# A change to a kernel

A Trainium2 kernel in raw Bass. Each change is traced through the code before it is run; then its result is given, and at the end why.

## The inputs

The reference program's inputs, by name, type and shape:

~~~text
x: float32 [2, 2048, 512]
itok_B_0_15: int32 [2]
itok_B_0_7: int32 [2]
L0_cond_down_W: float32 [128, 512]
L0_cond_down_b: float32 [128]
L0_cond_up_W: float32 [512, 128]
L0_cond_up_b: float32 [512]
L0_cond_expert_W: float32 [16, 128, 128]
L0_cond_expert_b: float32 [16, 128]
L0_cond_domain_emb: float32 [16, 128]
L0_cond_ln_gamma: float32 [512]
L0_cond_ln_beta: float32 [512]
L1_cond_Wi: float32 [8, 512, 2048]
L1_cond_bi: float32 [8, 2048]
L1_cond_Wo: float32 [8, 2048, 512]
L1_cond_bo: float32 [8, 512]
L1_cond_gamma: float32 [8, 512]
L1_cond_beta: float32 [8, 512]
~~~

## The kernel

This version passes the check below. Parts that the changes do not touch are left out, as marked.

~~~python
from contextlib import ExitStack
import concourse.bass as bass
from concourse import mybir
ALU = mybir.AluOpType
ACT = mybir.ActivationFunctionType
F32 = mybir.dt.float32
F32R = mybir.dt.float32r
I32 = mybir.dt.int32
P = 128
BATCH, SEQ, D = 2, 2048, 512
A = 128
FF = 2048
E0, E1 = 16, 8
EPS0, EPS1 = 1e-5, 1e-12
TOK = 512
SUB = TOK // P
KD = D // P
CH = FF // P
BLK = 32
TILES = BATCH * SEQ // TOK
PER_BATCH = SEQ // TOK
WI_AHEAD, WO_AHEAD = 4, 2
WI_RING, WO_RING, H_RING = 4, 4, 4
UP_AT, NORM_AT, TURN_AT, SPLIT_AT = (4, 6, 8, 10), (5, 7, 9, 11), (6, 8, 10, 12), (7, 9, 11, 13)
WARM = (14, 1, 12, 6)
EARLY = 4
LATE = 4
def adapter_ffn(nc, xT_d, x_d, ids_d, down_d, upW_d, exp_d, vec0_d, w_d, bi_d, vec1_d, out_d):
    with ExitStack() as ctx:
        def sb(name, shape, dt=F32):
            return ctx.enter_context(nc.sbuf_tensor(name, shape, dt))
        def sem(name):
            return ctx.enter_context(nc.semaphore(name))
# ... lines 34 to 36 left out
        x1t = [sb(f"x1t{i}", [P, 2, KD, TOK], F32R) for i in range(2)]
        rows = sb("rows", [P, 2, SUB, D])
        h = sb("h", [P, H_RING, 2, TOK], F32R)
        xt_raw = sb("xt_raw", [P, KD, TOK])
        xt = sb("xt", [P, 2, 2, TOK], F32R)
        hid = sb("hid", [P, 2, TOK], F32R)
        down_w = sb("down_w", [P, 2, KD, A], F32R)
        up_w = sb("up_w", [P, 2, D], F32R)
        exp_w = sb("exp_w", [P, 2, A], F32R)
        exp_b = sb("exp_b", [P, 2, P], F32R)
        fold_w = sb("fold_w", [P, BATCH, 2, D], F32R)
        bi_now = sb("bi_now", [P, 2, CH])
        down_raw = sb("down_raw", [P, D + 1])
        up_raw = rows[:, 1, 0, :]
        exp_raw = sb("exp_raw", [P, BATCH, A + 2])
        exp_off = down_raw[:, 0:A]
        ident = sb("ident", [P, P])
        up_b = sb("up_b", [P, BATCH, D])
# ... lines 55 to 59 left out
        ids_all = sb("ids_all", [P, BATCH], I32)
        valid = sb("valid", [P, 3, BATCH])
# ... lines 62 to 70 left out
        ps_h = ctx.enter_context(nc.psum_tensor("ps_h", [P, 2, TOK], F32))
        acc = ctx.enter_context(nc.psum_tensor("acc", [P, SUB, D], F32))
        ps0 = ctx.enter_context(nc.psum_tensor("ps0", [P, 2, TOK], F32))
        def xt_part(u, k):
            return x1t[1][:, :, k, :] if isinstance(u, int) and u == 0 else xt[:, k % 2, :, :]
        def hidden_bank(t, c):
            return acc[:, c - 2, :] if isinstance(t, int) and t == 0 and c in (2, 3) else ps_h[:, c % 2, :]
        ids_landed = sem("ids_landed")
        valid_ready, pool_step = sem("valid_ready"), sem("pool_step")
        ids_all_landed = sem("ids_all_landed")
        down_landed, up_landed, up_b_landed = sem("down_landed"), sem("up_landed"), sem("up_b_landed")
        exp_landed = [sem(f"exp_landed{b}") for b in range(BATCH)]
# ... lines 83 to 85 left out
        xt_first = [sem(f"xt_first{k}") for k in range(KD)]
        xt_landed = sem("xt_landed")
# ... lines 88 to 90 left out
        idx_ready = sem("idx_ready")
        setup_step = sem("setup_step")
        const_ready = sem("const_ready")
        down_w_hi, down_w_ready = sem("down_w_hi"), sem("down_w_ready")
        up_w_hi, up_w_ready = sem("up_w_hi"), sem("up_w_ready")
        exp_w_ready, exp_b_ready = sem("exp_w_ready"), sem("exp_b_ready")
        fold_done, fold_hi, fold_split = sem("fold_done"), sem("fold_hi"), sem("fold_split")
# ... lines 98 to 103 left out
        xt_hi, xt_split = sem("xt_hi"), sem("xt_split")
        down_done = sem("down_done")
        up_done, turned = sem("up_done"), sem("turned")
        hid_hi, hid_split = sem("hid_hi"), sem("hid_split")
        bi_now_ready = sem("bi_now_ready")
        rows_seen, turned_seen = sem("rows_seen"), sem("turned_seen")
        xb_ready = sem("xb_ready")
# ... lines 111 to 120 left out
        x1t_hi, x1t_split = sem("x1t_hi"), sem("x1t_split")
        res_ready = sem("res_ready")
        def wait(eng, s, value):
            if not isinstance(value, int) or value > 0:
                eng.wait_ge(s, value)
        def ahead(t, bt, bu, c):
            return (t, bt, c) if c < CH else (t + 1, bu, c - CH)
        def for_tiles(eng, tile):
            tile(0, 0, 0, 0)
            with eng.Fori(0, (TILES - 2) // 2) as i:
                tile(2 * i + 1, 1, i // 2, (i + 1) // 2)
                tile(2 * i + 2, 0, (i + 1) // 2, (i + 1) // 2)
            tile(TILES - 1, (TILES - 1) % 2, BATCH - 1, None)
        block = ctx.enter_context(nc.Block())
        @block.sync
        def _(sp):
            sp.dma_start(ids[:, 0:2, :], ids_d.rearrange("p (i b) -> p i b", b=BATCH)).then_inc(ids_landed, 16)
            sp.dma_start(ids_all[:, :], ids_d[:, 0:BATCH].to_broadcast([P, BATCH])).then_inc(ids_all_landed, 16)
            sp.dma_start(up_raw, upW_d).then_inc(up_landed, 16)
            sp.wait_ge(idx_ready, 2)
            def load_exp(b):
                e = sp.value_load(idx[0:1, 0, b:b + 1], min_val=0, max_val=E0 - 1)
                sp.dma_start(exp_raw[:, b, :], exp_d[e, :, :]).then_inc(exp_landed[b], 16)
            load_exp(0)
            for s in range(SUB):
                sp.dma_start(rows[:, 0, s, :], x_d[0, s, :, :]).then_inc(rows_landed[s], 16)
                if s == 0:
                    sp.dma_start(up_b[:, 1:2, :], vec0_d[:, 0:1, :].to_broadcast([P, 1, D])).then_inc(up_b_landed, 16)
            e1 = [sp.value_load(idx[0:1, 1, b:b + 1], min_val=0, max_val=E1 - 1) for b in range(BATCH)]
            def load_w(b, c):
                sp.dma_start(w_raw[:, c, :, :], w_d[e1[b], c, :, :, :]).then_inc(w_landed[c], 16)
            def load_ffn(b):
                sp.dma_start(bi[:, b, :], bi_d[e1[b], :, :]).then_inc(bi_landed[b], 16)
                sp.dma_start(vec1[:, b, :, :], vec1_d[e1[b], :, :, :].to_broadcast([P, 3, D])).then_inc(ffn_landed[b], 16)
            load_w(0, 0)
            sp.dma_start(vec0[:, :, :], vec0_d[:, 1:3, :].to_broadcast([P, 2, D])).then_inc(vec0_landed, 16)
            load_w(0, 1)
            load_w(0, 2)
# ... lines 159 to 170 left out
            def load_xt(u):
                sp.wait_ge(xt_split, KD * u)
                sp.dma_start(xt_raw[:, :, :], xT_d[u, :, :, :]).then_inc(xt_landed, 16)
            def store_y(t, s, parity):
                if t < TILES - 1:
                    sp.wait_ge(y_ready, SUB * t + s + 1)
                elif s < SUB - 1:
                    sp.wait_ge(y_added, s + 1)
                else:
                    sp.wait_ge(y_ready, SUB * t + 1)
                sp.dma_start(out_d[t, s, :, :], rows[:, parity, s, :]).then_inc(y_stored[s], 16)
            def load_rows(u, s, parity):
                sp.wait_ge(y_stored[s], 16 * (u - 1))
                sp.dma_start(rows[:, parity, s, :], x_d[u, s, :, :]).then_inc(rows_landed[s], 16)
            def turn(t, parity, xt_too):
                if xt_too:
                    load_xt(t + 2)
                store_y(t - 1, 0, 1 - parity)
                for s in range(1, SUB):
                    store_y(t - 1, s, 1 - parity)
                    load_rows(t + 1, s - 1, 1 - parity)
                load_rows(t + 1, SUB - 1, 1 - parity)
# ... lines 193 to 207 left out
        def _(pool):
# ... lines 209 to 213 left out
            def wi_rest(t, c):
                pool.wait_ge(wi_hi, CH * t + c + 1)
                slot = wi[:, c % WI_RING, :, :, :]
                pool.tensor_tensor(slot[:, 1], w_raw[:, c, 0, :].rearrange("p (k i) -> p k i", k=KD),
                                   slot[:, 0].bitcast(F32), ALU.subtract).then_inc(wi_lo, 1)
            def wo_rest(t, c):
                pool.wait_ge(wo_hi, CH * t + c + 1)
                slot = wo[:, c % WO_RING, :, :]
                pool.tensor_tensor(slot[:, 1], w_raw[:, c, 1, :], slot[:, 0].bitcast(F32),
                                   ALU.subtract).then_inc(wo_lo, 1)
            def inverse_root(blk, t, s):
                pool.wait_ge(var_ready[blk], SUB * t + s + 1)
                pool.tensor_tensor(rstd[blk][:, s:s + 1], var[blk][:, s:s + 1], neghalf[:, :],
                                   ALU.pow).then_inc(rstd_ready[blk], 1)
            def add_up_bias(u, bu, s, parity):
                pool.wait_ge(rows_landed[s], 16 * (u + 1))
                pool.sem_inc(rows_seen, 1)
                r = rows[:, parity, s, :]
                pool.tensor_tensor(r, r, up_b[:, bu, :], ALU.add).then_inc(xb_ready, 1)
            def add_out_bias(u, bu, s, parity):
                pool.wait_ge(turned, SUB * u + s + 1)
                pool.sem_inc(turned_seen, 1)
                r = rows[:, parity, s, :]
                pool.tensor_tensor(r, r, vec1[:, bu, 0, :], ALU.add).then_inc(res_ready, 1)
            def times_gamma(s):
                pool.wait_ge(act_centered, s + 1)
                r = rows[:, 1, s, :]
                pool.tensor_tensor(r, r, vec1[:, BATCH - 1, 1, :], ALU.mult).then_inc(times_gamma_done, 1)
            def add_beta(s, scaled, count):
                pool.wait_ge(scaled, count)
                r = rows[:, 1, s, :]
                pool.tensor_tensor(r, r, vec1[:, BATCH - 1, 2, :], ALU.add).then_inc(y_added, 1)
            steps = [0]
            def step(ins):
                steps[0] += 1
                ins.then_inc(pool_step, 1)
                pool.wait_ge(pool_step, steps[0])
            pool.wait_ge(down_w_hi, 1)
            pool.tensor_tensor(down_w[:, 1, :, :], down_raw[:, 0:D].rearrange("p (k i) -> p k i", k=KD),
                               down_w[:, 0, :, :].bitcast(F32), ALU.subtract).then_inc(down_w_ready, 1)
            pool.wait_ge(valid_ready, 1)
            pool.wait_ge(down_w_ready, 1)
            step(pool.tensor_scalar(exp_off[:, :], ident[:, :], valid[:, 1, 0:1], None, ALU.mult))
            pool.wait_ge(exp_landed[0], 16)
            w = exp_raw[:, 0, 0:A]
            step(pool.tensor_scalar(w, w, valid[:, 0, 0:1], None, ALU.mult))
            step(pool.tensor_tensor(w, w, exp_off[:, :], ALU.add))
            step(pool.tensor_copy(exp_w[:, 0, :], w))
            pool.tensor_tensor(exp_w[:, 1, :], w, exp_w[:, 0, :].bitcast(F32), ALU.subtract).then_inc(exp_w_ready, 1)
            pool.wait_ge(up_b_landed, 16)
            for s in range(SUB):
                add_up_bias(0, 1, s, 0)
            inverse_root(0, 0, 0)
            inverse_root(0, 0, 1)
            wi_rest(0, 0)
            wi_rest(0, 1)
            inverse_root(0, 0, 2)
            inverse_root(0, 0, 3)
            wi_rest(0, 2)
            wi_rest(0, 3)
            wo_rest(0, 0)
            wo_rest(0, 1)
# ... lines 276 to 278 left out
            def tile(t, parity, bt, bu):
                more = bu is not None
                for c in range(CH):
                    if more or c + WI_AHEAD < CH:
                        wi_rest(*ahead(t, bt, bu, c + WI_AHEAD)[::2])
                    if c in (1, 2, 3, 4) and not (isinstance(t, int) and t == 0):
                        inverse_root(1, t - 1, c - 1)
                    if more and c in NORM_AT:
                        inverse_root(0, t + 1, NORM_AT.index(c))
                    if more or c + WO_AHEAD < CH:
                        wo_rest(*ahead(t, bt, bu, c + WO_AHEAD)[::2])
                    if c == 3 and isinstance(t, int) and t == 0:
                        pool.wait_ge(up_b_ready, 1)
                    if more and c in (3, 4, 5, 6):
                        add_up_bias(t + 1, bu, c - 3, 1 - parity)
                    if more and c in SPLIT_AT:
                        add_out_bias(t + 1, bu, SPLIT_AT.index(c), 1 - parity)
                    if isinstance(t, int) and t == 0 and c == CH - 1:
                        pool.wait_ge(up_b_ready, 2)
                        pool.wait_ge(ffn_landed[1], 16)
# ... lines 299 to 309 left out
        @block.scalar
        def _(act):
            act.dma_start(down_raw[:, :], down_d).then_inc(down_landed, 16)
            for k in range(KD):
                act.dma_start(xt_raw[:, k, :], xT_d[0, :, k, :]).then_inc(xt_first[k], 16)
            act.wait_ge(const_ready, 2)
            act.activation(warm[:, :], neghalf[:, :], ACT.Gelu)
            def xt_round(u, k):
                if isinstance(u, int) and u == 0:
                    act.wait_ge(xt_first[k], 16)
                else:
                    act.wait_ge(xt_landed, 16 * u)
                    act.wait_ge(down_done, KD * u + k - 1)
                act.activation(xt_part(u, k)[:, 0], xt_raw[:, k, :], ACT.Copy).then_inc(xt_hi, 1)
            def hidden(u):
                act.wait_ge(down_done, KD * (u + 1))
                act.activation(hid[:, 0, :], ps0[:, 0, :], ACT.Gelu, bias=down_raw[:, D:D + 1])
                act.activation(ps0[:, 0, :], ps0[:, 0, :], ACT.Gelu, bias=down_raw[:, D:D + 1]).then_inc(hid_hi, 1)
            def fold_round(b):
                act.wait_ge(fold_done, b + 1)
                act.activation(fold_w[:, b, 0, :], ps0[:, 1, :], ACT.Copy).then_inc(fold_hi, 1)
            def x1t_round(u, s, parity):
                act.wait_ge(turned, SUB * u + s + 1)
                act.activation(x1t[parity][:, 0, :, s * P:(s + 1) * P],
                               ps0[:, s % 2, :].rearrange("p (k i) -> p k i", k=KD), ACT.Copy).then_inc(x1t_hi, 1)
            def wi_round(t, bt, c):
                act.wait_ge(w_landed[c], 16 * (bt + 1))
                wait(act, mm1_done, CH * t + c - WI_RING + 1)
                act.activation(wi[:, c % WI_RING, 0, :, :],
                               w_raw[:, c, 0, :].rearrange("p (k i) -> p k i", k=KD), ACT.Copy).then_inc(wi_hi, 1)
            def wo_round(t, bt, c):
                act.wait_ge(w_landed[c], 16 * (bt + 1))
                wait(act, mm2_done, SUB * (CH * t + c - WO_RING + 1))
                act.activation(wo[:, c % WO_RING, 0, :], w_raw[:, c, 1, :], ACT.Copy).then_inc(wo_hi, 1)
            def gelu(t, c, parity):
                if c == 0:
                    act.wait_ge(bi_now_ready, t + 1)
                act.wait_ge(mm1_done, CH * t + c + 1)
                bias = bi_now[:, parity, c:c + 1]
                bank = hidden_bank(t, c)
                act.activation(h[:, c % H_RING, 0, :], bank, ACT.Gelu, bias=bias)
                act.activation(bank, bank, ACT.Gelu, bias=bias).then_inc(gelu_done, 1)
            for k in range(KD):
                xt_round(0, k)
            act.wait_ge(up_landed, 16)
            act.activation(up_w[:, 0, :], up_raw, ACT.Copy).then_inc(up_w_hi, 1)
            act.wait_ge(down_landed, 16)
            hidden(0)
            fold_round(0)
            wi_round(0, 0, 0)
            wi_round(0, 0, 1)
            x1t_round(0, 0, 0)
            x1t_round(0, 1, 0)
            for c in range(2, WI_AHEAD):
                wi_round(0, 0, c)
            for c in range(WO_AHEAD):
                wo_round(0, 0, c)
            x1t_round(0, 2, 0)
            x1t_round(0, 3, 0)
            for c in range(EARLY):
                gelu(0, c, 0)
            def tile(t, parity, bt, bu):
                more = bu is not None
                for c in range(CH):
                    if more and c in SPLIT_AT:
                        x1t_round(t + 1, SPLIT_AT.index(c), 1 - parity)
                    if more and c in (0, 1):
                        xt_round(t + 1, 2 * c)
                        xt_round(t + 1, 2 * c + 1)
                    if more or c + WI_AHEAD < CH:
                        wi_round(*ahead(t, bt, bu, c + WI_AHEAD))
                    if more or c + WO_AHEAD < CH:
                        wo_round(*ahead(t, bt, bu, c + WO_AHEAD))
                    if isinstance(t, int) and t == 0 and c + 2 < EARLY:
                        pass
                    elif c + 2 < CH:
                        gelu(t, c + 2, parity)
                    elif more:
                        gelu(t + 1, c + 2 - CH, 1 - parity)
                    if more and c == 1:
                        hidden(t + 1)
                    if isinstance(t, int) and t == 0 and c == 3:
                        fold_round(1)
            for_tiles(act, tile)
            def center(s):
                act.wait_ge(negmean_ready, s + 1)
                r = rows[:, 1, s, :]
                act.activation(r, r, ACT.Identity, bias=negmean[:, s:s + 1]).then_inc(act_centered, 1)
            def scale(s, count):
                act.wait_ge(times_gamma_done, count)
                act.wait_ge(rstd_ready[1], SUB * (TILES - 1) + s + 1)
                r = rows[:, 1, s, :]
                act.activation(r, r, ACT.Identity, scale=rstd[1][:, s:s + 1]).then_inc(act_scaled, 1)
# ... lines 403 to 408 left out
        def _(dve):
            steps = [0]
            def step(ins):
                steps[0] += 1
                ins.then_inc(setup_step, 1)
                dve.wait_ge(setup_step, steps[0])
            dve.wait_ge(ids_landed, 16)
            dve.tensor_scalar(idx[:, 0, :], ids[:, 0, :], 0.0, float(E0 - 1), ALU.max, ALU.min).then_inc(idx_ready, 1)
            step(dve.tensor_scalar(ids[:, 2, :], ids[:, 1, :], 0.0, float(E1), ALU.is_lt, ALU.mult))
            step(dve.tensor_tensor(ids[:, 3, :], ids[:, 1, :], ids[:, 2, :], ALU.add))
            dve.tensor_scalar(idx[:, 1, :], ids[:, 3, :], 0.0, float(E1 - 1), ALU.max, ALU.min).then_inc(idx_ready, 1)
            def split(dst_hi, dst_lo, src):
                step(dve.tensor_copy(dst_hi, src))
                step(dve.tensor_tensor(dst_lo, src, dst_hi.bitcast(F32), ALU.subtract))
            def chunks(a, n=KD):
                return a.rearrange("p (k i) -> p k i", k=n)
            def xt_rest(u, k):
                dve.wait_ge(xt_hi, KD * u + k + 1)
                part = xt_part(u, k)
                dve.tensor_tensor(part[:, 1], xt_raw[:, k, :], part[:, 0].bitcast(F32),
                                  ALU.subtract).then_inc(xt_split, 1)
            def hid_rest(u):
                dve.wait_ge(hid_hi, u + 1)
                dve.tensor_tensor(hid[:, 1, :], ps0[:, 0, :], hid[:, 0, :].bitcast(F32),
                                  ALU.subtract).then_inc(hid_split, 1)
            def fold_rest(b):
                dve.wait_ge(fold_hi, b + 1)
                dve.tensor_tensor(fold_w[:, b, 1, :], ps0[:, 1, :], fold_w[:, b, 0, :].bitcast(F32),
                                  ALU.subtract).then_inc(fold_split, 1)
            def up_bias(b, bank):
                dve.wait_ge(bias_done, b + 1)
                dve.tensor_tensor(up_b[:, b, :], bank, up_b[:, 1, :], ALU.add).then_inc(up_b_ready, 1)
            def normalize(blk, t, subs, part, row, gamma, beta, eps, done):
                for s in subs:
                    dve.wait_ge(sum_ready[blk], SUB * t + s + 1)
                    dve.bn_stats(stats[blk][:, s, :], part(s)).then_inc(stats_ready[blk], 1)
                for s in subs:
                    dve.wait_ge(stats_ready[blk], SUB * t + s + 1)
                    dve.sem_inc(stats_seen[blk], 1)
                    dve.bn_aggr(mv[blk][:, s, :], stats[blk][:, s, :]).then_inc(mv_ready[blk], 1)
                for s in subs:
                    dve.wait_ge(mv_ready[blk], SUB * t + s + 1)
                    dve.tensor_scalar(var[blk][:, s:s + 1], mv[blk][:, s, 1:2], eps, None,
                                      ALU.add).then_inc(var_ready[blk], 1)
                for s in subs:
                    dve.scalar_tensor_tensor(out=part(s), in0=part(s), scalar=mv[blk][:, s, 0:1], in1=gamma,
# ... lines 455 to 461 left out
            def adapter_sum(u, s, parity, bank):
                r = rows[:, parity, s, :]
                dve.wait_ge(up_done, SUB * u + s + 1)
                dve.wait_ge(xb_ready, SUB * u + s + 1)
                dve.tensor_tensor(bank, bank, r, ALU.add).then_inc(sum_ready[0], 1)
            def adapter_rows(u, subs, parity, bank):
                normalize(0, u, subs, bank, lambda s: rows[:, parity, s, :], g0, be0, EPS0, x1_ready)
            def turn_blocks(u, s, parity):
                dve.wait_ge(x1_ready, SUB * u + s + 1)
                for q in range(P // BLK):
                    for g in range(P // BLK):
                        src = chunks(rows[q * BLK:(q + 1) * BLK, parity, s, :])[:, :, g * BLK:(g + 1) * BLK]
                        dst = chunks(ps0[g * BLK:(g + 1) * BLK, s % 2, :])[:, :, q * BLK:(q + 1) * BLK]
                        last = dve.transpose(dst, src)
                last.then_inc(turned, 1)
            def x1t_rest(u, s, parity):
                dve.wait_ge(x1t_hi, SUB * u + s + 1)
                part = x1t[parity][:, :, :, s * P:(s + 1) * P]
                dve.tensor_tensor(part[:, 1], chunks(ps0[:, s % 2, :]), part[:, 0].bitcast(F32),
                                  ALU.subtract).then_inc(x1t_split, 1)
            def h_rest(t, c):
                dve.wait_ge(gelu_done, CH * t + c + 1)
                dve.tensor_tensor(h[:, c % H_RING, 1, :], hidden_bank(t, c), h[:, c % H_RING, 0, :].bitcast(F32),
                                  ALU.subtract).then_inc(h_split, 1)
# ... lines 486 to 493 left out
            def out_rows(t, bt, subs, parity):
                row = lambda s: rows[:, parity, s, :]
                normalize(1, t, subs, row, row, vec1[:, bt, 1, :], vec1[:, bt, 2, :],
                          EPS1, y_ready)
# ... lines 498 to 505 left out
            def end_shared(t, s, parity):
                dve.wait_ge(act_centered, s + 1)
                dve.wait_ge(rstd_ready[1], SUB * t + s + 1)
                r = rows[:, parity, s, :]
                dve.scalar_tensor_tensor(out=r, in0=r, scalar=rstd[1][:, s:s + 1], in1=vec1[:, BATCH - 1, 1, :],
                                         op0=ALU.mult, op1=ALU.mult).then_inc(dve_scaled, 1)
            def expert_matrix(b):
                step(dve.tensor_scalar(exp_off[:, :], ident[:, :], valid[:, 1, b:b + 1], None, ALU.mult))
                dve.wait_ge(exp_landed[b], 16)
                w = exp_raw[:, b, 0:A]
                step(dve.scalar_tensor_tensor(out=w, in0=w, scalar=valid[:, 0, b:b + 1], in1=exp_off[:, :],
                                              op0=ALU.mult, op1=ALU.add))
                step(dve.tensor_copy(exp_w[:, 0, :], w))
                dve.tensor_tensor(exp_w[:, 1, :], w, exp_w[:, 0, :].bitcast(F32), ALU.subtract).then_inc(exp_w_ready, 1)
            def expert_bias(b):
                dve.wait_ge(exp_landed[b], 16)
                step(dve.tensor_tensor(hid_b[:, :], exp_raw[:, b, A:A + 1], valid[:, 0, b:b + 1], ALU.mult))
                step(dve.tensor_tensor(hid_b[:, :], hid_b[:, :], exp_raw[:, b, A + 1:A + 2], ALU.add))
                wide = hid_b[:, :].to_broadcast([P, P])
                step(dve.tensor_copy(exp_b[:, 0, :], wide))
                dve.tensor_tensor(exp_b[:, 1, :], wide, exp_b[:, 0, :].bitcast(F32), ALU.subtract).then_inc(exp_b_ready, 1)
            dve.wait_ge(ids_all_landed, 16)
            step(dve.tensor_scalar(valid[:, 0, :], ids_all[:, :], 0.0, None, ALU.is_ge))
            step(dve.tensor_scalar(valid[:, 1, :], ids_all[:, :], float(E0), None, ALU.is_lt))
            step(dve.tensor_tensor(valid[:, 0, :], valid[:, 0, :], valid[:, 1, :], ALU.mult))
            dve.tensor_scalar(valid[:, 1, :], valid[:, 0, :], -1.0, 1.0, ALU.mult, ALU.add).then_inc(valid_ready, 1)
            dve.wait_ge(down_landed, 16)
            dve.tensor_copy(down_w[:, 0, :, :], chunks(down_raw[:, 0:D])).then_inc(down_w_hi, 1)
            for k in range(KD):
                xt_rest(0, k)
            dve.wait_ge(up_w_hi, 1)
            dve.tensor_tensor(up_w[:, 1, :], up_raw, up_w[:, 0, :].bitcast(F32), ALU.subtract).then_inc(up_w_ready, 1)
            dve.wait_ge(valid_ready, 1)
            expert_bias(0)
            hid_rest(0)
            fold_rest(0)
            def acc_part(s):
                return acc[:, s, :]
            adapter_sum(0, 0, 0, acc_part(0))
            adapter_sum(0, 1, 0, acc_part(1))
# ... lines 546 to 551 left out
            adapter_rows(0, (2, 3), 0, acc_part)
            x1t_rest(0, 2, 0)
            x1t_rest(0, 3, 0)
            dve.wait_ge(bi_landed[0], 16)
            dve.tensor_copy(bi_now[:, 0, :], bi[:, 0, :]).then_inc(bi_now_ready, 1)
            for c in range(EARLY):
                h_rest(0, c)
            up_bias(0, ps0[:, 1, :])
            def tile(t, parity, bt, bu):
                more = bu is not None
                for c in range(CH):
                    if more and c in (0, 1):
                        xt_rest(t + 1, 2 * c)
                        xt_rest(t + 1, 2 * c + 1)
                    if more and c == 0:
                        dve.tensor_copy(bi_now[:, 1 - parity, :], bi[:, bu, :]).then_inc(bi_now_ready, 1)
                    if more and c == 2:
                        hid_rest(t + 1)
                    if c == 2 and isinstance(t, int) and t == 0:
                        dve.wait_ge(exp_w_ready, 1)
                        dve.wait_ge(fold_done, 1)
                        expert_matrix(1)
                        expert_bias(1)
                    if c == 4 and isinstance(t, int) and t == 0:
                        fold_rest(1)
                    if c == 5 and isinstance(t, int) and t == 0:
                        up_bias(1, ps0[:, 1, :])
                    if c in (1, 2, 3, 4) and not (isinstance(t, int) and t == 0):
                        out_rows(t - 1, (t - 1) // PER_BATCH, (c - 1,), 1 - parity)
                    if c == 9 and isinstance(t, int) and t == 0:
                        dve.wait_ge(bi_landed[1], 16)
                        for b in range(BATCH):
                            dve.wait_ge(ffn_landed[b], 16)
                    if more and c in SPLIT_AT:
                        x1t_rest(t + 1, SPLIT_AT.index(c), 1 - parity)
                    if more and c in NORM_AT:
                        s = NORM_AT.index(c)
                        adapter_sum(t + 1, s, 1 - parity, ps0[:, s % 2, :])
                        adapter_rows(t + 1, (s,), 1 - parity, lambda s: ps0[:, s % 2, :])
                    if more and c in TURN_AT:
                        turn_blocks(t + 1, TURN_AT.index(c), 1 - parity)
                    if isinstance(t, int) and t == 0 and c + 2 < EARLY:
                        pass
                    elif more or c + 2 < CH:
                        h_rest(*ahead(t, bt, bu, c + 2)[::2])
                for s in range(SUB):
                    take_acc(t, s, parity)
                    if not more and s < SUB - 1:
                        if s == 2:
                            end_shared(t, 1, parity)
                        start_shared(t, s, parity)
                    elif not more:
                        out_rows(t, BATCH - 1, (s,), parity)
            for_tiles(dve, tile)
        @block.tensor
        def _(pe):
            def three(out, left, right, start, stop):
                pe.matmul(out, left[0], right[0], start=start, stop=False)
                pe.matmul(out, left[0], right[1], start=False, stop=False)
                return pe.matmul(out, left[1], right[0], start=False, stop=stop)
            def up_products(bank, c, parity, a, b):
                for k in range(KD):
                    last = three(bank[:, a:b], [wi[:, c % WI_RING, i, k, :] for i in (0, 1)],
                                 [x1t[parity][:, i, k, a:b] for i in (0, 1)], k == 0, k == KD - 1)
                return last
            def up_layer(t, c, parity):
                n = CH * t + c
                pe.wait_ge(wi_lo, n + 1)
                if c == 0:
                    pe.wait_ge(x1t_split, SUB * (t + 1))
                wait(pe, h_split, n - 1)
                up_products(ps_h[:, c % 2, :], c, parity, 0, TOK).then_inc(mm1_done, 1)
            def down_product(c, s):
                three(acc[:, s, :], [h[:, c % H_RING, i, s * P:(s + 1) * P] for i in (0, 1)],
                      [wo[:, c % WO_RING, i, :] for i in (0, 1)], c == 0, c == CH - 1).then_inc(mm2_done, 1)
            def down_layer(t, c):
# ... lines 628 to 631 left out
                for s in (2, 3, 0, 1) if first else range(SUB):
                    if first and s < 2:
                        pe.wait_ge(h_split, s + 3)
                    elif c == 0:
                        wait(pe, sum_ready[1], SUB * (t - 1) + s + 1)
                    down_product(c, s)
            def adapter_down(u, k):
                pe.wait_ge(xt_split, KD * u + k + 1)
                if k == 0:
                    wait(pe, x1t_split, SUB * u - 1)
                three(ps0[:, 0, :], [down_w[:, i, k, :] for i in (0, 1)], [xt_part(u, k)[:, i] for i in (0, 1)],
                      k == 0, k == KD - 1).then_inc(down_done, 1)
            def fold_product(b):
                pe.wait_ge(exp_w_ready, b + 1)
                pe.wait_ge(up_w_ready, 1)
                wait(pe, x1t_split, SUB * b)
                three(ps0[:, 1, :], [exp_w[:, i, :] for i in (0, 1)], [up_w[:, i, :] for i in (0, 1)],
                      True, True).then_inc(fold_done, 1)
            def bias_product(b, bank, alone=True):
                pe.wait_ge(exp_b_ready, b + 1)
                return three(bank, [exp_b[:, i, :] for i in (0, 1)], [up_w[:, i, :] for i in (0, 1)], True, alone)
            def adapter_up(u, bu, s, bank, alone=True):
                pe.wait_ge(hid_split, u + 1)
                three(bank, [hid[:, i, s * P:(s + 1) * P] for i in (0, 1)],
                      [fold_w[:, bu, i, :] for i in (0, 1)], alone, True).then_inc(up_done, 1)
            def turn(s):
                pe.wait_ge(x1_ready, s + 1)
                for k in range(KD):
                    last = pe.transpose(ps0[:, s % 2, k * P:(k + 1) * P], rows[:, 0, s, k * P:(k + 1) * P], ident[:, :])
                last.then_inc(turned, 1)
            def keep_warm(n, bank):
                for _ in range(n):
                    pe.matmul(bank[:, 0:P], ident[:, :], ident[:, :], start=True, stop=True)
            def early_products(c, s):
                pe.wait_ge(wi_lo, c + 1)
                return up_products(hidden_bank(0, c), c, 0, (s - 1) * P, (s + 1) * P)
            pe.wait_ge(const_ready, 3)
            keep_warm(WARM[0], ps_h[:, 1, :])
            pe.wait_ge(down_w_ready, 1)
            for k in range(KD):
                adapter_down(0, k)
            keep_warm(WARM[1], ps_h[:, 1, :])
            fold_product(0)
            for s in range(SUB):
                if s % 2 == 0:
                    for i in (s, s + 1):
                        bias_product(0, acc[:, i, :], alone=False)
                pe.wait_ge(fold_split, 1)
                adapter_up(0, 0, s, acc[:, s, :], alone=False)
            keep_warm(WARM[2], ps_h[:, 1, :])
            turn(0)
            turn(1)
            keep_warm(WARM[3], ps_h[:, 1, :])
            pe.wait_ge(x1t_split, 2)
            for c in range(EARLY - 1):
                early_products(c, 1)
            turn(2)
            turn(3)
            early_products(EARLY - 1, 1)
            pe.wait_ge(x1t_split, SUB)
            for c in range(EARLY):
                early_products(c, SUB - 1).then_inc(mm1_done, 1)
            bias_product(0, ps0[:, 1, :]).then_inc(bias_done, 1)
            def tile(t, parity, bt, bu):
                more = bu is not None
                for c in range(CH):
                    early = isinstance(t, int) and t == 0 and c + 2 < EARLY
                    if early:
                        pass
                    elif c + 2 < CH:
                        up_layer(t, c + 2, parity)
                    elif more:
                        up_layer(t + 1, c + 2 - CH, 1 - parity)
                    if early:
                        down_layer(t, c)
                    if more and c in (0, 1):
                        adapter_down(t + 1, 2 * c)
                        adapter_down(t + 1, 2 * c + 1)
                    if c == 3 and isinstance(t, int) and t == 0:
                        fold_product(1)
                    if c == 4 and isinstance(t, int) and t == 0:
                        pe.wait_ge(fold_split, 2)
                        bias_product(1, ps0[:, 1, :]).then_inc(bias_done, 1)
                    if more and c in UP_AT:
                        s = UP_AT.index(c)
                        if s:
                            pe.wait_ge(x1t_split, SUB * (t + 1) + s - 1)
                        if s == 1 and isinstance(t, int) and t == 0:
                            pe.wait_ge(up_b_ready, 2)
                        adapter_up(t + 1, bu, s, ps0[:, s % 2, :])
                    if early:
                        pass
                    elif more or c < CH - LATE:
                        down_layer(t, c)
                    elif c == CH - 1:
                        order = [(s, j) for s in range(SUB) for j in range(CH - LATE, CH)]
                        order[LATE - 1:LATE + 1] = order[LATE:LATE - 2:-1]
                        for s, j in order:
                            if s == 0:
                                pe.wait_ge(wo_lo, CH * t + j + 1)
                                pe.wait_ge(h_split, CH * t + j + 1)
                            down_product(j, s)
            for_tiles(pe, tile)
def kernel(x, itok_B_0_15, itok_B_0_7, L0_cond_down_W, L0_cond_down_b, L0_cond_up_W, L0_cond_up_b,
# ... lines 736 to 743 left out
    arrays = {
        "xT": x.reshape(TILES, TOK, KD, P).transpose(0, 3, 2, 1),
        "x": x.reshape(TILES, SUB, P, D),
        "ids": np.concatenate([np.asarray(itok_B_0_15), np.asarray(itok_B_0_7)]).reshape(1, 2 * BATCH),
        "down": np.concatenate([np.asarray(L0_cond_down_W).reshape(A, KD, P).transpose(2, 1, 0).reshape(P, KD * A),
                                np.asarray(L0_cond_down_b).reshape(A, 1)], axis=1),
        "up_w": np.asarray(L0_cond_up_W).T,
        "exp": np.concatenate([np.asarray(L0_cond_expert_W),
                               np.asarray(L0_cond_expert_b).reshape(E0, A, 1),
                               np.asarray(L0_cond_domain_emb).reshape(E0, A, 1)], axis=2),
        "vec0": np.stack([np.asarray(L0_cond_up_b), np.asarray(L0_cond_ln_gamma),
                          np.asarray(L0_cond_ln_beta)]).reshape(1, 3, D),
        "w": np.concatenate([wi, wo], axis=3),
# ... lines 757 to 762 left out
    for name, a in arrays.items():
        a = np.ascontiguousarray(a)
        ins[f"in_{name}"] = a
        args.append(nc.dram_tensor(f"in_{name}", a.shape, mybir.dt.from_np(a.dtype), kind="ExternalInput").ap())
    args.append(nc.dram_tensor("out", (TILES, SUB, P, D), F32, kind="ExternalOutput").ap())
# ... lines 768 to 771 left out
~~~

## The check

Each version is built for the chip and then run in the instruction-level simulator with its race detector on. The run must end, and the outputs must be finite and agree with the reference within bounds. A version can fail by a data race, a semaphore race, a deadlock, NaN or inf, wrong values, a read of memory that it has not written, or a refusal by the build. The simulator fills memory that was never written with NaN and refuses most reads of bytes that still belong to an earlier tile. The race detector takes semaphore waits and drains, with what follows from them, as order. Queue order serves between TensorE's matmuls and transposes, except in the row-tile case below; on another engine it does not order a compute instruction's write after an earlier compute instruction's read, whatever the distance. It also counts as data races, when nothing orders them, two engines on one PSUM bank and 32-partition quadrant, reads included; two matmuls from different row tiles of one tiling mode into one bank and quadrant; and two Pool instructions in which different Q7 cores both read or both write the same 16 partitions, the cores being counted from each operand's start partition. A wait on an engine's compute instruction covers its earlier compute instructions. Most reads of SBUF or PSUM bytes last written under another tensor's name are refused, padding included.

## Change 1, to the kernel above

~~~diff
--- before.py
+++ after.py
@@ -14,6 +14,7 @@
 EPS0, EPS1 = 1e-5, 1e-12
 TOK = 512
 SUB = TOK // P
+HALF = TOK // 2
 KD = D // P
 CH = FF // P
 BLK = 32
@@ -22,7 +23,7 @@
 WI_AHEAD, WO_AHEAD = 4, 2
 WI_RING, WO_RING, H_RING = 4, 4, 4
 UP_AT, NORM_AT, TURN_AT, SPLIT_AT = (4, 6, 8, 10), (5, 7, 9, 11), (6, 8, 10, 12), (7, 9, 11, 13)
-WARM = (14, 1, 12, 6)
+WARM = (11, 1, 8, 6)
 EARLY = 4
 LATE = 4
 def adapter_ffn(nc, xT_d, x_d, ids_d, down_d, upW_d, exp_d, vec0_d, w_d, bi_d, vec1_d, out_d):
@@ -46,9 +47,10 @@
         exp_b = sb("exp_b", [P, 2, P], F32R)
         fold_w = sb("fold_w", [P, BATCH, 2, D], F32R)
         bi_now = sb("bi_now", [P, 2, CH])
-        down_raw = sb("down_raw", [P, D + 1])
+        down_raw = sb("down_raw", [P, D])
         up_raw = rows[:, 1, 0, :]
-        exp_raw = sb("exp_raw", [P, BATCH, A + 2])
+        exp_raw = sb("exp_raw", [P, BATCH, A + 3])
+        down_b = exp_raw[:, 0, A + 2:A + 3]
         exp_off = down_raw[:, 0:A]
         ident = sb("ident", [P, P])
         up_b = sb("up_b", [P, BATCH, D])
@@ -72,7 +74,11 @@
         acc = ctx.enter_context(nc.psum_tensor("acc", [P, SUB, D], F32))
         ps0 = ctx.enter_context(nc.psum_tensor("ps0", [P, 2, TOK], F32))
         def xt_part(u, k):
-            return x1t[1][:, :, k, :] if isinstance(u, int) and u == 0 else xt[:, k % 2, :, :]
+            return xt[:, k % 2, :, :]
+        def half(j):
+            return slice(j // 2 * HALF, (j // 2 + 1) * HALF)
+        def pair(j):
+            return slice(j % 2 * 2, j % 2 * 2 + 2)
         def hidden_bank(t, c):
             return acc[:, c - 2, :] if isinstance(t, int) and t == 0 and c in (2, 3) else ps_h[:, c % 2, :]
         ids_landed = sem("ids_landed")
@@ -91,7 +97,7 @@
         idx_ready = sem("idx_ready")
         setup_step = sem("setup_step")
         const_ready = sem("const_ready")
-        down_w_hi, down_w_ready = sem("down_w_hi"), sem("down_w_ready")
+        down_w_ready = sem("down_w_ready")
         up_w_hi, up_w_ready = sem("up_w_hi"), sem("up_w_ready")
         exp_w_ready, exp_b_ready = sem("exp_w_ready"), sem("exp_b_ready")
         fold_done, fold_hi, fold_split = sem("fold_done"), sem("fold_hi"), sem("fold_split")
@@ -104,6 +110,7 @@
         xt_hi, xt_split = sem("xt_hi"), sem("xt_split")
         down_done = sem("down_done")
         up_done, turned = sem("up_done"), sem("turned")
+        half_hi, half_split = sem("half_hi"), sem("half_split")
         hid_hi, hid_split = sem("hid_hi"), sem("hid_split")
         bi_now_ready = sem("bi_now_ready")
         rows_seen, turned_seen = sem("rows_seen"), sem("turned_seen")
@@ -136,12 +143,12 @@
         def _(sp):
             sp.dma_start(ids[:, 0:2, :], ids_d.rearrange("p (i b) -> p i b", b=BATCH)).then_inc(ids_landed, 16)
             sp.dma_start(ids_all[:, :], ids_d[:, 0:BATCH].to_broadcast([P, BATCH])).then_inc(ids_all_landed, 16)
-            sp.dma_start(up_raw, upW_d).then_inc(up_landed, 16)
             sp.wait_ge(idx_ready, 2)
             def load_exp(b):
                 e = sp.value_load(idx[0:1, 0, b:b + 1], min_val=0, max_val=E0 - 1)
                 sp.dma_start(exp_raw[:, b, :], exp_d[e, :, :]).then_inc(exp_landed[b], 16)
             load_exp(0)
+            sp.dma_start(up_raw, upW_d).then_inc(up_landed, 16)
             for s in range(SUB):
                 sp.dma_start(rows[:, 0, s, :], x_d[0, s, :, :]).then_inc(rows_landed[s], 16)
                 if s == 0:
@@ -248,10 +255,12 @@
                 steps[0] += 1
                 ins.then_inc(pool_step, 1)
                 pool.wait_ge(pool_step, steps[0])
-            pool.wait_ge(down_w_hi, 1)
-            pool.tensor_tensor(down_w[:, 1, :, :], down_raw[:, 0:D].rearrange("p (k i) -> p k i", k=KD),
-                               down_w[:, 0, :, :].bitcast(F32), ALU.subtract).then_inc(down_w_ready, 1)
-            pool.wait_ge(valid_ready, 1)
+            pool.wait_ge(ids_all_landed, 16)
+            step(pool.tensor_scalar(valid[:, 0, :], ids_all[:, :], 0.0, None, ALU.is_ge))
+            step(pool.tensor_scalar(valid[:, 1, :], ids_all[:, :], float(E0), None, ALU.is_lt))
+            step(pool.tensor_tensor(valid[:, 0, :], valid[:, 0, :], valid[:, 1, :], ALU.mult))
+            step(pool.tensor_scalar(valid[:, 1, :], valid[:, 0, :], -1.0, 1.0, ALU.mult, ALU.add))
+            pool.sem_inc(valid_ready, 1)
             pool.wait_ge(down_w_ready, 1)
             step(pool.tensor_scalar(exp_off[:, :], ident[:, :], valid[:, 1, 0:1], None, ALU.mult))
             pool.wait_ge(exp_landed[0], 16)
@@ -263,13 +272,13 @@
             pool.wait_ge(up_b_landed, 16)
             for s in range(SUB):
                 add_up_bias(0, 1, s, 0)
+            wi_rest(0, 0)
             inverse_root(0, 0, 0)
             inverse_root(0, 0, 1)
-            wi_rest(0, 0)
             wi_rest(0, 1)
+            wi_rest(0, 2)
             inverse_root(0, 0, 2)
             inverse_root(0, 0, 3)
-            wi_rest(0, 2)
             wi_rest(0, 3)
             wo_rest(0, 0)
             wo_rest(0, 1)
@@ -310,21 +319,25 @@
         @block.scalar
         def _(act):
             act.dma_start(down_raw[:, :], down_d).then_inc(down_landed, 16)
-            for k in range(KD):
-                act.dma_start(xt_raw[:, k, :], xT_d[0, :, k, :]).then_inc(xt_first[k], 16)
+            for j in range(KD):
+                act.dma_start(xt_raw[:, pair(j), half(j)], xT_d[0, :, pair(j), half(j)]).then_inc(xt_first[j], 16)
             act.wait_ge(const_ready, 2)
             act.activation(warm[:, :], neghalf[:, :], ACT.Gelu)
+            def first_round(j):
+                act.wait_ge(xt_first[j], 16)
+                act.activation(x1t[1][:, 0, pair(j), half(j)], xt_raw[:, pair(j), half(j)], ACT.Copy).then_inc(xt_hi, 1)
             def xt_round(u, k):
-                if isinstance(u, int) and u == 0:
-                    act.wait_ge(xt_first[k], 16)
-                else:
-                    act.wait_ge(xt_landed, 16 * u)
-                    act.wait_ge(down_done, KD * u + k - 1)
+                act.wait_ge(xt_landed, 16 * u)
+                act.wait_ge(down_done, KD * u + k - 1)
                 act.activation(xt_part(u, k)[:, 0], xt_raw[:, k, :], ACT.Copy).then_inc(xt_hi, 1)
+            def first_hidden(j, done):
+                act.wait_ge(down_done, j + 2)
+                act.activation(hid[:, 0, half(j)], ps0[:, 0, half(j)], ACT.Gelu, bias=down_b)
+                act.activation(ps0[:, 0, half(j)], ps0[:, 0, half(j)], ACT.Gelu, bias=down_b).then_inc(done, 1)
             def hidden(u):
                 act.wait_ge(down_done, KD * (u + 1))
-                act.activation(hid[:, 0, :], ps0[:, 0, :], ACT.Gelu, bias=down_raw[:, D:D + 1])
-                act.activation(ps0[:, 0, :], ps0[:, 0, :], ACT.Gelu, bias=down_raw[:, D:D + 1]).then_inc(hid_hi, 1)
+                act.activation(hid[:, 0, :], ps0[:, 0, :], ACT.Gelu, bias=down_b)
+                act.activation(ps0[:, 0, :], ps0[:, 0, :], ACT.Gelu, bias=down_b).then_inc(hid_hi, 1)
             def fold_round(b):
                 act.wait_ge(fold_done, b + 1)
                 act.activation(fold_w[:, b, 0, :], ps0[:, 1, :], ACT.Copy).then_inc(fold_hi, 1)
@@ -349,23 +362,26 @@
                 bank = hidden_bank(t, c)
                 act.activation(h[:, c % H_RING, 0, :], bank, ACT.Gelu, bias=bias)
                 act.activation(bank, bank, ACT.Gelu, bias=bias).then_inc(gelu_done, 1)
-            for k in range(KD):
-                xt_round(0, k)
+            for j in range(KD):
+                first_round(j)
             act.wait_ge(up_landed, 16)
             act.activation(up_w[:, 0, :], up_raw, ACT.Copy).then_inc(up_w_hi, 1)
-            act.wait_ge(down_landed, 16)
-            hidden(0)
+            act.wait_ge(exp_landed[0], 16)
+            first_hidden(0, half_hi)
             fold_round(0)
+            first_hidden(2, hid_hi)
             wi_round(0, 0, 0)
             wi_round(0, 0, 1)
+            wi_round(0, 0, 2)
             x1t_round(0, 0, 0)
             x1t_round(0, 1, 0)
-            for c in range(2, WI_AHEAD):
-                wi_round(0, 0, c)
+            wi_round(0, 0, 3)
             for c in range(WO_AHEAD):
                 wo_round(0, 0, c)
             x1t_round(0, 2, 0)
             x1t_round(0, 3, 0)
+            xt_round(1, 0)
+            xt_round(1, 1)
             for c in range(EARLY):
                 gelu(0, c, 0)
             def tile(t, parity, bt, bu):
@@ -373,7 +389,7 @@
                 for c in range(CH):
                     if more and c in SPLIT_AT:
                         x1t_round(t + 1, SPLIT_AT.index(c), 1 - parity)
-                    if more and c in (0, 1):
+                    if more and c in (0, 1) and not (isinstance(t, int) and t == 0 and c == 0):
                         xt_round(t + 1, 2 * c)
                         xt_round(t + 1, 2 * c + 1)
                     if more or c + WI_AHEAD < CH:
@@ -427,6 +443,15 @@
                 part = xt_part(u, k)
                 dve.tensor_tensor(part[:, 1], xt_raw[:, k, :], part[:, 0].bitcast(F32),
                                   ALU.subtract).then_inc(xt_split, 1)
+            def first_rest(j):
+                dve.wait_ge(xt_hi, j + 1)
+                part = x1t[1][:, :, pair(j), half(j)]
+                dve.tensor_tensor(part[:, 1], xt_raw[:, pair(j), half(j)], part[:, 0].bitcast(F32),
+                                  ALU.subtract).then_inc(xt_split, 1)
+            def first_hid_rest(j, ready, done):
+                dve.wait_ge(ready, 1)
+                dve.tensor_tensor(hid[:, 1, half(j)], ps0[:, 0, half(j)], hid[:, 0, half(j)].bitcast(F32),
+                                  ALU.subtract).then_inc(done, 1)
             def hid_rest(u):
                 dve.wait_ge(hid_hi, u + 1)
                 dve.tensor_tensor(hid[:, 1, :], ps0[:, 0, :], hid[:, 0, :].bitcast(F32),
@@ -524,21 +549,19 @@
                 wide = hid_b[:, :].to_broadcast([P, P])
                 step(dve.tensor_copy(exp_b[:, 0, :], wide))
                 dve.tensor_tensor(exp_b[:, 1, :], wide, exp_b[:, 0, :].bitcast(F32), ALU.subtract).then_inc(exp_b_ready, 1)
-            dve.wait_ge(ids_all_landed, 16)
-            step(dve.tensor_scalar(valid[:, 0, :], ids_all[:, :], 0.0, None, ALU.is_ge))
-            step(dve.tensor_scalar(valid[:, 1, :], ids_all[:, :], float(E0), None, ALU.is_lt))
-            step(dve.tensor_tensor(valid[:, 0, :], valid[:, 0, :], valid[:, 1, :], ALU.mult))
-            dve.tensor_scalar(valid[:, 1, :], valid[:, 0, :], -1.0, 1.0, ALU.mult, ALU.add).then_inc(valid_ready, 1)
             dve.wait_ge(down_landed, 16)
-            dve.tensor_copy(down_w[:, 0, :, :], chunks(down_raw[:, 0:D])).then_inc(down_w_hi, 1)
-            for k in range(KD):
-                xt_rest(0, k)
+            step(dve.tensor_copy(down_w[:, 0, :, :], chunks(down_raw[:, :])))
+            dve.tensor_tensor(down_w[:, 1, :, :], chunks(down_raw[:, :]), down_w[:, 0, :, :].bitcast(F32),
+                              ALU.subtract).then_inc(down_w_ready, 1)
+            for j in range(KD):
+                first_rest(j)
             dve.wait_ge(up_w_hi, 1)
             dve.tensor_tensor(up_w[:, 1, :], up_raw, up_w[:, 0, :].bitcast(F32), ALU.subtract).then_inc(up_w_ready, 1)
+            first_hid_rest(0, half_hi, half_split)
             dve.wait_ge(valid_ready, 1)
             expert_bias(0)
-            hid_rest(0)
             fold_rest(0)
+            first_hid_rest(2, hid_hi, hid_split)
             def acc_part(s):
                 return acc[:, s, :]
             adapter_sum(0, 0, 0, acc_part(0))
@@ -552,6 +575,8 @@
             adapter_rows(0, (2, 3), 0, acc_part)
             x1t_rest(0, 2, 0)
             x1t_rest(0, 3, 0)
+            xt_rest(1, 0)
+            xt_rest(1, 1)
             dve.wait_ge(bi_landed[0], 16)
             dve.tensor_copy(bi_now[:, 0, :], bi[:, 0, :]).then_inc(bi_now_ready, 1)
             for c in range(EARLY):
@@ -560,7 +585,7 @@
             def tile(t, parity, bt, bu):
                 more = bu is not None
                 for c in range(CH):
-                    if more and c in (0, 1):
+                    if more and c in (0, 1) and not (isinstance(t, int) and t == 0 and c == 0):
                         xt_rest(t + 1, 2 * c)
                         xt_rest(t + 1, 2 * c + 1)
                     if more and c == 0:
@@ -638,9 +663,15 @@
             def adapter_down(u, k):
                 pe.wait_ge(xt_split, KD * u + k + 1)
                 if k == 0:
-                    wait(pe, x1t_split, SUB * u - 1)
+                    pe.wait_ge(x1t_split, SUB * u - 1)
                 three(ps0[:, 0, :], [down_w[:, i, k, :] for i in (0, 1)], [xt_part(u, k)[:, i] for i in (0, 1)],
                       k == 0, k == KD - 1).then_inc(down_done, 1)
+            def first_down(j):
+                pe.wait_ge(xt_split, j + 1)
+                for k in (j % 2 * 2, j % 2 * 2 + 1):
+                    last = three(ps0[:, 0, half(j)], [down_w[:, i, k, :] for i in (0, 1)],
+                                 [x1t[1][:, i, k, half(j)] for i in (0, 1)], k == 0, k == KD - 1)
+                last.then_inc(down_done, 1)
             def fold_product(b):
                 pe.wait_ge(exp_w_ready, b + 1)
                 pe.wait_ge(up_w_ready, 1)
@@ -651,7 +682,10 @@
                 pe.wait_ge(exp_b_ready, b + 1)
                 return three(bank, [exp_b[:, i, :] for i in (0, 1)], [up_w[:, i, :] for i in (0, 1)], True, alone)
             def adapter_up(u, bu, s, bank, alone=True):
-                pe.wait_ge(hid_split, u + 1)
+                if isinstance(u, int) and u == 0 and s < 2:
+                    pe.wait_ge(half_split, 1)
+                else:
+                    pe.wait_ge(hid_split, u + 1)
                 three(bank, [hid[:, i, s * P:(s + 1) * P] for i in (0, 1)],
                       [fold_w[:, bu, i, :] for i in (0, 1)], alone, True).then_inc(up_done, 1)
             def turn(s):
@@ -668,14 +702,12 @@
             pe.wait_ge(const_ready, 3)
             keep_warm(WARM[0], ps_h[:, 1, :])
             pe.wait_ge(down_w_ready, 1)
-            for k in range(KD):
-                adapter_down(0, k)
+            for j in range(KD):
+                first_down(j)
             keep_warm(WARM[1], ps_h[:, 1, :])
             fold_product(0)
             for s in range(SUB):
-                if s % 2 == 0:
-                    for i in (s, s + 1):
-                        bias_product(0, acc[:, i, :], alone=False)
+                bias_product(0, acc[:, s, :], alone=False)
                 pe.wait_ge(fold_split, 1)
                 adapter_up(0, 0, s, acc[:, s, :], alone=False)
             keep_warm(WARM[2], ps_h[:, 1, :])
@@ -745,12 +777,12 @@
         "xT": x.reshape(TILES, TOK, KD, P).transpose(0, 3, 2, 1),
         "x": x.reshape(TILES, SUB, P, D),
         "ids": np.concatenate([np.asarray(itok_B_0_15), np.asarray(itok_B_0_7)]).reshape(1, 2 * BATCH),
-        "down": np.concatenate([np.asarray(L0_cond_down_W).reshape(A, KD, P).transpose(2, 1, 0).reshape(P, KD * A),
-                                np.asarray(L0_cond_down_b).reshape(A, 1)], axis=1),
+        "down": np.asarray(L0_cond_down_W).reshape(A, KD, P).transpose(2, 1, 0).reshape(P, KD * A),
         "up_w": np.asarray(L0_cond_up_W).T,
         "exp": np.concatenate([np.asarray(L0_cond_expert_W),
                                np.asarray(L0_cond_expert_b).reshape(E0, A, 1),
-                               np.asarray(L0_cond_domain_emb).reshape(E0, A, 1)], axis=2),
+                               np.asarray(L0_cond_domain_emb).reshape(E0, A, 1),
+                               np.broadcast_to(np.asarray(L0_cond_down_b).reshape(1, A, 1), (E0, A, 1))], axis=2),
         "vec0": np.stack([np.asarray(L0_cond_up_b), np.asarray(L0_cond_ln_gamma),
                           np.asarray(L0_cond_ln_beta)]).reshape(1, 3, D),
         "w": np.concatenate([wi, wo], axis=3),
~~~

### Trace

**Step 1. The hunks in order.**
- `HALF = 256`; `WARM` counts become 11, 1, 8, 6.
- `down_raw` shrinks to `[P, D]`; `exp_raw` grows to `A + 3` columns; `down_b = exp_raw[:, 0, 130:131]`.
- `xt_part` always gives `xt`; `half(j)` and `pair(j)` are added.
- Semaphore `down_w_hi` is removed; `half_hi` and `half_split` are added.
- SP: the `up_raw` load moves after `load_exp(0)`.
- Pool: takes over the `valid` computation and `valid_ready`; loses the `down_w` low part; `wi_rest` and `inverse_root` are reordered.
- ACT: `xt_raw` loads by (pair, half); `first_round` writes `x1t[1]`; `first_hidden` works on halves of `ps0[:, 0]`; `xt_round(1, 0..1)` moves into the prologue.
- DVE: `first_rest`, `first_hid_rest`, both parts of `down_w`; `xt_rest(1, 0..1)` moves into the prologue.
- PE: `first_down` writes halves of `ps0[:, 0]`; `adapter_up` waits on `half_split` for s < 2; `bias_product` runs once per s.
- Host: the down bias moves from `down` into `exp`.

**Step 2. Indices.** j = 0, 1, 2, 3 give half 0:256, 0:256, 256:512, 256:512 and pair 0:2, 2:4, 0:2, 2:4. The four loads cover `xt_raw` once. `first_down(j)` raises `down_done` once each, to 1, 2, 3, 4. `xt_hi` and `xt_split` also reach 4 for tile 0, so the later counts `KD * u + k` still agree.

**Step 3. Banks.** `ps0` is `[P, 2, TOK]` in F32: 512 × 4 = 2048 bytes per index, one bank each. `ps0[:, 0, 0:256]` and `ps0[:, 0, 256:512]` are bytes 0 to 1023 and 1024 to 2047 of one bank, on all 128 partitions, so on all four quadrants.

**Step 4. Accumulation in the shared bank.** Does the second `start` spoil the first half? `start` is `k == 0`, true in j = 0 and j = 2. The group of half 0 covers k = 0..3 in j = 0, 1 and ends before j = 2 begins. The Trainium skill, "PSUM — Partial Sum Buffer", states that matmuls start and complete in program order, and that a first matmul clears the written-bits of the bank but not the data. Half 0 keeps its finished sums, and k = 0 of j = 2 overwrites half 1. The sums themselves are right.

**Step 5. ACT on half 0 against PE on half 1.** `first_hidden(0, half_hi)` begins with `act.wait_ge(down_done, j + 2)`, which is `down_done >= 2`. That value is reached when `first_down(1)` ends. ACT then reads `ps0[:, 0, 0:256]` and writes it in place.

PE goes on to `first_down(2)` and `first_down(3)`, six matmuls each into `ps0[:, 0, 256:512]`. Their only waits are `pe.wait_ge(xt_split, j + 1)`, at 3 and 4. These come from `first_rest(2)` and `first_rest(3)`, which wait on `xt_hi` 3 and 4 from `first_round`. All four `first_round` calls precede `first_hidden(0)` on ACT, so these waits put PE after nothing in `first_hidden`.

Is ACT held behind `down_done >= 4` by another path? Its earlier waits are:
- `const_ready >= 2`, from setup, before the PE work.
- `xt_first[j]`, DMA completions issued by ACT itself.
- `up_landed` and `exp_landed[0]`, SP DMAs issued after `sp.wait_ge(idx_ready, 2)`, which follows only `ids_landed` and DVE's first steps.

None of these follows a matmul of j = 2 or 3. The passing code had `act.wait_ge(down_done, KD * (u + 1))`, that is 4, before touching the bank; the prologue no longer calls it. The same PSUM page states that two engines on one bank and quadrant collide even at different columns, and the check counts that as a data race. The two Gelu activations of `first_hidden(0)` and the twelve matmuls of `first_down(2)` and `first_down(3)` share a bank with no order in either direction.

**Step 6. DVE on half 0.** `first_hid_rest(0, half_hi, half_split)` waits `half_hi >= 1` and reads `ps0[:, 0, 0:256]`. Its earlier waits are `ids_landed`, `setup_step` after its own steps, `down_landed`, `xt_hi` up to 4 and `up_w_hi`. Through `half_hi` it knows only `down_done >= 2`, so it too is unordered against j = 2, 3.

Against ACT's `first_hidden(2, hid_hi)`: that waits `down_done >= 4`, after `fold_round(0)` waited `fold_done >= 1`. `fold_product(0)` waits `exp_w_ready`, `up_w_ready` and no `x1t_split` (value 0). `up_w_ready` is raised by the DVE instruction just before `first_hid_rest(0)`, so it does not cover that read. ACT on half 1 and DVE on half 0 form a further unordered pair in this bank, met later than the pair in step 5.

**Step 7. `down_b`.** SP writes it in `exp_raw[:, 0, :]`, now 131 columns, matching the host array of A + 3. ACT waits `exp_landed[0]` before the first use. Pool rewrites only columns `0:A`; `expert_bias` reads 128 and 129. Column 130 holds the same bias for every expert. Written before read, and never rewritten.

**Step 8. `valid` on Pool.** Each instruction goes through `step`, so `pool.sem_inc(valid_ready, 1)` follows the wait on the last one. DVE waits `valid_ready` before `expert_bias(0)`. All operands are SBUF from partition 0. On whether the builder accepts `is_ge` and `is_lt` with an I32 input on Pool, the Trainium skill does not say; this stays open.

**Step 9. `exp_off` over `down_raw`.** Pool writes `down_raw[:, 0:128]` after `pool.wait_ge(down_w_ready, 1)`. That increment now sits on DVE's subtract, the last reader of `down_raw`, after the stepped copy. The wait closes it.

**Step 10. Moved `xt_round(1, 0..1)`.** They wait `xt_landed >= 16` and `down_done >= 3, 4`; `xt` has no tile-0 reader now. The load of `xT_d[1]` into `xt_raw` waits `xt_split >= 4`; its lines are left out. `xt_rest(1, 0..1)` wait `xt_hi` 5, 6, raised after `x1t_round(0, 3, 0)` and before `gelu`, and DVE reaches them after `x1t_rest(0, 3, 0)`. No cycle appears in the printed lines.

**Step 11. Reordered rounds.** ACT's `wi_round(0, 0, 2)` needs only `w_landed[2]`, and `load_w(0, 2)` follows no further wait. Pool's `wi_rest(0, 0)` needs `wi_hi >= 1`, after `first_hidden(2)` and `fold_round(0)`, which need Pool's `exp_w_ready`, raised earlier on Pool. `wi_rest(0, 2)` needs `wi_hi >= 3`, which precedes `x1t_round(0, 0, 0)`. Part of DVE's prologue is left out. `adapter_up` for s = 0, 1 reads `hid` columns 0:256 behind `half_split`; s = 2, 3 wait `hid_split`. Each `acc[:, s]` is its own bank, with bias first and `start` true.

**Step 12. Weighing.** The missing order in step 5 holds on every schedule, since no wait links the accesses, and it arises in the prologue, before any output. The pairs in step 6 come after it and are of the same kind. A build refusal of the Pool compares is possible but not shown by any printed line. The forecast is a data race: a PSUM bank conflict on `ps0[:, 0]` between ACT's `first_hidden(0)` and PE's `first_down(2)` and `first_down(3)`.

Verdict before the run: it fails with a data race (chance of passing: 3 in 100).

### Result

The version failed with a data race.

~~~text
PsumBankConflict: PSUM bank conflict (core 0): Activation READ(ps0) and the earlier PE WRITE(ps0) both use PSUM bank 6, partitions 0-31, and nothing orders them: the earlier instruction is PE instruction #29 and engine Activation is only synchronized with PE instructions through #23.
Prior Instruction I-3096 :  PE Matmult out=[dt.float32@ps0_set+256:[[1024, 128], [1, 256]]] in=[dt.float32r@x1t1_set+768:[[4096, 128], [1, 256]], dt.float32r@down_w_set+640:[[1024, 128], [1, 128]]] start_tensor_calc=False stop_tensor_calc=False tile_size=(128, 128) tile_position=(0, 0)  update:S[down_done]++1
Current Instruction I-1089 : ACT Activation wait:S[down_done]>=2 out=[dt.float32r@hid_set:[[1024, 128], [1, 256]]] in=[dt.float32@ps0_set:[[1024, 128], [1, 256]], dt.float32@exp_raw_set+130:[[262, 128], [1, 1]], 1, 0] func=ActivationFunctionType.Gelu 
~~~

## Trying a fix

Step 5 found this: Activation's `first_hidden(0, half_hi)` waits `S[down_done]>=2`, PE #23, while PE #29 at `ps0_set+256` belongs to `first_down(2)` in the same bank 6. Step 6's ACT/DVE pair needs mending too. Moving half 1 to the idle `ps_h[:, 0]` separates both pairs and keeps the early half.

~~~diff
--- before.py
+++ after.py
@@ -78,4 +78,6 @@
         def half(j):
             return slice(j // 2 * HALF, (j // 2 + 1) * HALF)
+        def first_bank(j):
+            return (ps0 if j < 2 else ps_h)[:, 0, half(j)]
         def pair(j):
             return slice(j % 2 * 2, j % 2 * 2 + 2)
@@ -333,6 +335,6 @@
             def first_hidden(j, done):
                 act.wait_ge(down_done, j + 2)
-                act.activation(hid[:, 0, half(j)], ps0[:, 0, half(j)], ACT.Gelu, bias=down_b)
-                act.activation(ps0[:, 0, half(j)], ps0[:, 0, half(j)], ACT.Gelu, bias=down_b).then_inc(done, 1)
+                act.activation(hid[:, 0, half(j)], first_bank(j), ACT.Gelu, bias=down_b)
+                act.activation(first_bank(j), first_bank(j), ACT.Gelu, bias=down_b).then_inc(done, 1)
             def hidden(u):
                 act.wait_ge(down_done, KD * (u + 1))
@@ -451,5 +453,5 @@
             def first_hid_rest(j, ready, done):
                 dve.wait_ge(ready, 1)
-                dve.tensor_tensor(hid[:, 1, half(j)], ps0[:, 0, half(j)], hid[:, 0, half(j)].bitcast(F32),
+                dve.tensor_tensor(hid[:, 1, half(j)], first_bank(j), hid[:, 0, half(j)].bitcast(F32),
                                   ALU.subtract).then_inc(done, 1)
             def hid_rest(u):
@@ -670,5 +672,5 @@
                 pe.wait_ge(xt_split, j + 1)
                 for k in (j % 2 * 2, j % 2 * 2 + 1):
-                    last = three(ps0[:, 0, half(j)], [down_w[:, i, k, :] for i in (0, 1)],
+                    last = three(first_bank(j), [down_w[:, i, k, :] for i in (0, 1)],
                                  [x1t[1][:, i, k, half(j)] for i in (0, 1)], k == 0, k == KD - 1)
                 last.then_inc(down_done, 1)
~~~

Half 1 now has its own bank for PE, ACT and DVE, so half 0 meets no later matmul. `keep_warm` stays in `ps_h[:, 1]`. The next writer of `ps_h[:, 0]`, `early_products(0, 1)`, waits `x1t_split` 2, raised by DVE likely after `first_hid_rest(2, hid_hi, hid_split)`; that part of the prologue is left out. No space or count changes. The risk is a second fault hidden in the left-out loads or in the moved `xt_round` calls. Chance of passing: 85 in 100.

The patched version passed the check.

The run confirms that giving half 1 the bank `ps_h[:, 0]` cures the fault; the patched version was not run on a chip. No wait is added, and the early start on half 0 stays. The forecast's "likely after" can be settled from printed lines: `adapter_up(0, 0, 2, ...)` makes PE wait for `hid_split` 1, which `first_hid_rest(2, hid_hi, hid_split)` raises, and PE issues `early_products(0, 1)` after it. Another place was `first_hidden`: waiting for all four `down_done` counts, and for `half_split` before half 1, would give up that overlap.

## Why change 1 failed

The rule comes from the check and from the Trainium skill, "PSUM — Partial Sum Buffer": two engines may not touch one bank and quadrant unordered, even at disjoint columns. In the passing kernel `hidden(0)` waited for `down_done >= 4` before touching the bank, so all of its matmuls had ended.

A chip would be harmed where the accesses overlap in time (not run): the same page reports a collision error and mostly wrong reads.

The trace in hindsight. Step 5 decided it.

Steps 10 and 11 rested partly on left-out lines, the load of `xT_d[1]` and part of DVE's prologue; the patched version passed with those lines as they are.

Step 8's doubt is settled: the build accepted `is_ge` and `is_lt` on Pool, since the failing run reached the simulator and the patched version passed. The ACT and DVE pair of step 6 was not reported, and no run tested it alone; in the patched version the two halves lie in different banks.

To carry over. When a PSUM result is split by columns so that a reader can start early, work out the bank of each part. Where parts share a bank and quadrant, any two accesses by different engines, reads included, must be ordered one way or the other; otherwise the parts need different banks.
